# A change to a kernel

A Trainium2 kernel in raw Bass. Each change is traced through the code before it is run; then its result is given, and at the end why.

## The inputs

From the reference program:

~~~python
kernel_name = 'mk_macaron_d1_jaxref_r8_b13800'
_drawn_inputs = setup_inputs
def setup_inputs(seed: int=0):
    np.random.seed(seed)
    _w = jnp.asarray
    def _L0_attn_setup():
        import math
        import jax, jax.numpy as jnp
        import numpy as np
        HEADS = 16
        key = jax.random.key(seed)
        k1, k2, k3, k4, k5 = jax.random.split(key, 5)
        B, S, D = (2, 256, 128)
        return {'x': jax.random.normal(k1, (B, S, D), dtype=jnp.float32), 'Wqkv': jax.random.normal(k2, (3 * D, D), dtype=jnp.float32) * (1.0 / math.sqrt(D)), 'bqkv': jax.random.normal(k3, (3 * D,), dtype=jnp.float32) * 0.02, 'Wo': jax.random.normal(k4, (D, D), dtype=jnp.float32) * (1.0 / math.sqrt(D)), 'bo': jax.random.normal(k5, (D,), dtype=jnp.float32) * 0.02}
    _L0_attn_in = _L0_attn_setup()
    def _L0_ffn_setup():
        import jax, jax.numpy as jnp
        import numpy as np
        D_MODEL = 128
        D_MLP = 512
        N_EXPERTS = 8
        TOP_K = 2
        BATCH = 1
        POS = 256
        key = jax.random.key(seed)
        k0, k1, k2, k3, k4 = jax.random.split(key, 5)
        s = 0.02
        x = jax.random.normal(k0, (BATCH, POS, D_MODEL), jnp.float32)
        W_gate = jax.random.normal(k1, (D_MODEL, N_EXPERTS), jnp.float32) * s
        We_gate = jax.random.normal(k2, (N_EXPERTS, D_MODEL, D_MLP), jnp.float32) * s
        We_in = jax.random.normal(k3, (N_EXPERTS, D_MODEL, D_MLP), jnp.float32) * s
        We_out = jax.random.normal(k4, (N_EXPERTS, D_MLP, D_MODEL), jnp.float32) * s
        return {'x': x, 'W_gate': W_gate, 'We_gate': We_gate, 'We_in': We_in, 'We_out': We_out}
    _L0_ffn_in = _L0_ffn_setup()
    _d = {'L0_attn_x': _L0_attn_in['x'], 'L0_attn_Wqkv': _L0_attn_in['Wqkv'], 'L0_attn_bqkv': _L0_attn_in['bqkv'], 'L0_attn_Wo': _L0_attn_in['Wo'], 'L0_attn_bo': _L0_attn_in['bo'], 'L0_ffn_W_gate': _L0_ffn_in['W_gate'], 'L0_ffn_We_gate': _L0_ffn_in['We_gate'], 'L0_ffn_We_in': _L0_ffn_in['We_in'], 'L0_ffn_We_out': _L0_ffn_in['We_out']}
    _x0 = _d['L0_attn_x']
    _d['L0_attn_x'] = jax.random.normal(jax.random.fold_in(jax.random.key(seed), 1), (4, 512, 128), dtype=_x0.dtype)
    del _x0
    return _d
def setup_inputs(seed=0):
    import zlib
    import numpy as np
    out = dict(_drawn_inputs(seed))
    spreads = {}
    factors = {'L0_attn_bqkv': 5.671,
     'L0_attn_bo': 2.837,
     'L0_ffn_W_gate': 8.0,
     'L0_ffn_We_gate': 7.041,
     'L0_ffn_We_in': 7.02,
     'L0_ffn_We_out': 7.017}
    for name, (base, spread) in spreads.items():
        noise = np.random.default_rng([zlib.crc32(name.encode()), seed]).standard_normal(out[name].shape)
        drawn = base * np.exp(spread * noise) if base else spread * noise
        out[name] = jnp.asarray(drawn.astype(out[name].dtype))
    for name, factor in factors.items():
        out[name] = (out[name] * factor).astype(out[name].dtype)
    return out
~~~

## The kernel

This version passes the check below. Parts that the changes do not touch are left out, as marked.

~~~python
import concourse.bass as bass
from concourse import mybir
from contextlib import ExitStack
B, S, D = 4, 512, 128
HEADS, HD = 16, 8
F, E = 512, 8
P = 128
TILES = B * S // P
SLOTS = -(-(2 * TILES + E - 1) // 4) * 4
BLK = S // HEADS
NB = P // BLK
G = D // HD
GC = P // BLK
NC = G // GC
KROWS = 3 * HD
WE = 3072
EPS = 1e-5
def tile_no(it, c):
    return c if it is None else it * 4 + c
def half_no(it, c):
    return c // 2 if it is None else it * 2 + c // 2
def quarter_no(it, c):
    return c // 4 if it is None else it + c // 4
def wait(eng, sem, value):
    if isinstance(value, int) and value <= 0:
        return
    eng.wait_ge(sem, value)
def wait_apart(eng, sem, value, ready):
    value = value if isinstance(value, int) else eng.snap(value)
    eng.wait_ge(ready, 1)
    eng.wait_ge(sem, value)
def macaron_kernel(nc, x_in, w_gate_up, w_down, w_att, w_router, b_qk, b_v, b_o, out,
                   slot_x, slot_y, qk_hop, max_hop, att_hop):
    f32, f32r, bf16 = mybir.dt.float32, mybir.dt.float32r, mybir.dt.bfloat16
    i32, u32 = mybir.dt.int32, mybir.dt.uint32
    ALU = mybir.AluOpType
    ACT = mybir.ActivationFunctionType
    X = mybir.AxisListType.X
    ds = bass.ds
    ctx = ExitStack()
    with ctx:
        def sb(name, shape, dt=f32):
            return ctx.enter_context(nc.sbuf_tensor(name, shape, dt))
        def ps(name, shape):
            return ctx.enter_context(nc.psum_tensor(name, shape, f32))
        def sem(name):
            return ctx.enter_context(nc.semaphore(name))
        x_sb = sb("x_sb", [P, TILES, D])
        w_exp = sb("w_exp", [P, E, WE], f32r)
        big = sb("big", [P, 8192])
        stack = sb("stack", [P, 4096], f32r)
        xn_v = sb("xn_v", [P, TILES * D])
        qz = sb("qz", [P, NB, S], f32r)
        kz = sb("kz", [P, NB, S], f32r)
        xT_split = sb("xT_split", [P, 512], f32r)
# ... lines 56 to 62 left out
        ident = sb("ident", [P, P])
# ... lines 64 to 67 left out
        slot_j = sb("slot_j", [1, SLOTS])
        before = sb("before", [P, E, E])
        halves = sb("halves", [P, 3, TILES])
        carrier = sb("carrier", [P, 1])
        st6 = sb("st6", [P, TILES + 1, 6])
        mv = sb("mv", [P, TILES + 1, 2])
        rs = sb("rs", [P, TILES + 1, 4])
# ... lines 75 to 92 left out
        posf = sb("posf", [P, TILES, 2])
        pos = sb("pos", [P, TILES, 2], u32)
        wts = sb("wts", [P, TILES, 2])
        pos_now = sb("pos_now", [P, 2, 2], u32)
        yg = sb("yg", [P, 2, 2, D])
        xn_t = sb("xn_t", [P, 2, D])
        xa_f = sb("xa_f", [P, P])
# ... lines 100 to 110 left out
        cmp = o_sb[:, 2 * P:3 * P].rearrange("p (e n) -> p e n", e=E)
        yB = oB
        xn_all = xn_v[:, :].rearrange("p (n d) -> p n d", n=TILES)
        v_st = xn_v[:, :].rearrange("p (r b c d) -> p r b c d", r=4, b=NB, c=NC)
        stage = big[:, 0:4 * 1536].rearrange("p (r c) -> p r c", r=4)
        zeros = big[:, 6144:7168]
        xg = big[:, 0:512].rearrange("p (r c) -> p r c", r=4)
        s_act = big[:, 512:1536].rearrange("p (r c) -> p r c", r=2)
        h_act = big[:, 1536:2560].rearrange("p (r c) -> p r c", r=2)
        y_out = big[:, 2560:2816].rearrange("p (r c) -> p r c", r=2)
        prob = big[:, :].rearrange("p (a b c s) -> p a b c s", a=2, b=NB, c=2)
        hT_h = stack[:, 0:1024].rearrange("p (r c) -> p r c", r=2)
        hT_l = stack[:, 1024:2048].rearrange("p (r c) -> p r c", r=2)
# ... lines 124 to 127 left out
        def q_st(r):
            return stack[:, 1024 * r:1024 * r + S]
        def k_st(r):
            return stack[:, 1024 * r + S:1024 * r + 2 * S]
# ... lines 132 to 135 left out
        PVB = ps("PVB", [P, 512])
        MISC = ps("MISC", [P, 512])
        SB = [S0, S1]
        ST = [ST0, ST1]
# ... lines 140 to 142 left out
        xg_p = PVB[:, 0:P]
        y_p = MISC[:, 0:2 * D]
        logit_p = MISC[:, 256:512].rearrange("p (k h e) -> p k h e", k=TILES, h=2)
        x_loaded, small_loaded, w_raw = sem("x_loaded"), sem("small_loaded"), [sem(f"w_raw{i}") for i in range(4)]
        zero_ready, zeroed, hop_init = sem("zero_ready"), sem("zeroed"), sem("hop_init")
        stack_ready, pads_ready = sem("stack_ready"), sem("pads_ready")
        a_qz, a_kz, v_ones = [sem(f"a_qz{b}") for b in range(NB)], sem("a_kz"), sem("v_ones")
        const_ready, pool_step = sem("const_ready"), sem("pool_step")
        w_hi_done, w_lo_done = sem("w_hi_done"), sem("w_lo_done")
        small_hi, small_done = sem("small_hi"), sem("small_done")
        dve_step = sem("dve_step")
        class Phase:
            def __init__(self, f):
# ... lines 156 to 158 left out
                    sem(f"xhi_{f}"), sem(f"xlo_{f}"), sem(f"logit_{f}"), sem(f"lgB_{f}"))
                self.lg, self.gap, self.exp2, self.sel = (
                    sem(f"lg_{f}"), sem(f"gap_{f}"), sem(f"exp2_{f}"), sem(f"sel_{f}"))
                self.rank, self.pos, self.slotw, self.sent = (
                    sem(f"rank_{f}"), sem(f"pos_{f}"), sem(f"slotw_{f}"), sem(f"sent_{f}"))
                self.xgT, self.xgh, self.xgl, self.gate = (
                    sem(f"xgT_{f}"), sem(f"xgh_{f}"), sem(f"xgl_{f}"), sem(f"gate_{f}"))
                self.up, self.silu, self.h, self.hT = (
                    sem(f"up_{f}"), sem(f"silu_{f}"), sem(f"h_{f}"), sem(f"hT_{f}"))
                self.hTh, self.hTl, self.outp, self.yB = (
                    sem(f"hTh_{f}"), sem(f"hTl_{f}"), sem(f"outp_{f}"), sem(f"yB_{f}"))
                self.y, self.half, self.combined, self.pos_now = (
                    sem(f"y_{f}"), sem(f"half_{f}"), sem(f"combined_{f}"), sem(f"pos_now_{f}"))
                self.xg = [sem(f"xg{r}_{f}") for r in range(4)]
                self.stored = [sem(f"stored{r}_{f}") for r in range(2)]
                self.gathered = [sem(f"gathered{r}_{f}") for r in range(2)]
        ffn = [Phase(0), Phase(1)]
        a_stats, a_rstd, a_xn, a_xT, a_xah, a_xal = map(sem, (
            "a_stats", "a_rstd", "a_xn", "a_xT", "a_xah", "a_xal"))
# ... lines 178 to 183 left out
        a_st, a_exp, a_pv, a_o = sem("a_st"), sem("a_exp"), sem("a_pv"), sem("a_o")
# ... lines 185 to 187 left out
        stored_out = sem("stored_out")
        a_pool_step, a_ob, a_bn, a_rec = map(sem, ("a_pool_step", "a_ob", "a_bn", "a_rec"))
        class Steps:
            def __init__(self, eng, s):
                self.eng, self.s, self.n = eng, s, 0
            def link(self, ins):
                self.n += 1
                ins.then_inc(self.s, 1)
                self.eng.wait_ge(self.s, self.n)
        def sync_program(sp):
            sp.dma_start(x_sb[:, :, :], x_in.rearrange("(n p) d -> p n d", p=P)).then_inc(x_loaded, 16)
            sp.dma_start(w_small[:, :], w_att).then_inc(small_loaded, 16)
            sp.dma_start(bqk_sb[:, :], b_qk).then_inc(small_loaded, 16)
            sp.dma_start(bv_sb[:, :], b_v).then_inc(small_loaded, 16)
            sp.dma_start(bo_sb[:, :], b_o).then_inc(small_loaded, 16)
            def expert_weights(e):
                r = e % 4
                wait(sp, w_lo_done, e - 3)
                sp.dma_start(stage[:, r, 0:1024].rearrange("p (k f) -> p k f", k=2),
                             w_gate_up[e:e + 1].rearrange("e k p f -> p (e k) f")).then_inc(w_raw[r], 16)
                sp.dma_start(stage[:, r, 1024:1536].rearrange("p (c d) -> p c d", c=4),
                             w_down[e:e + 1].rearrange("e (c p) d -> p (e c) d", p=P)).then_inc(w_raw[r], 16)
            for e in range(4):
                expert_weights(e)
            sp.wait_ge(stack_ready, 1)
            for r in range(2):
                sp.dma_start(qk_hop[r].rearrange("k p s -> p k s"),
                             stack[:, 0:2 * S].rearrange("p (k s) -> p k s", k=2).bitcast(f32)).then_inc(hop_init, 16)
            sp.wait_ge(zero_ready, 1)
            for a in range(0, SLOTS, 8):
                sp.dma_start(slot_x[a * P:(a + 8) * P, :].rearrange("(n p) d -> p n d", p=P),
                             zeros.rearrange("p (n d) -> p n d", d=D)).then_inc(zeroed, 16)
            for e in range(4, E):
                expert_weights(e)
            sp.wait_ge(hop_init, 32)
            slots_sp(sp, 0)
            attention_sp(sp)
            slots_sp(sp, 1)
            q = ffn[1]
            with sp.Fori(0, TILES // 4) as it:
                sp.wait_ge(q.combined, it * 4 + 4)
                sp.dma_start(out.rearrange("(n p) d -> p n d", p=P)[:, ds(it * 4, 4), :],
                             x_sb[:, ds(it * 4, 4), :]).then_inc(stored_out, 16)
            sp.wait_ge(stored_out, 16 * (TILES // 4))
        def slots_sp(sp, f):
            q = ffn[f]
            def load(it, c):
                j, r = tile_no(it, c), c % 4
                wait(sp, q.xgT, j - 3 if not isinstance(j, int) or j >= 4 else 0)
                sp.dma_start(xg[:, r, :], slot_x[ds(j * P, P), :]).then_inc(q.xg[r], 16)
            def store(it, c):
                j, r = tile_no(it, c), c % 2
                sp.wait_ge(q.y, j + 1)
                sp.dma_start(slot_y[ds(j * P, P), :], y_out[:, r, :]).then_inc(q.stored[r], 16)
            sp.wait_ge(q.sent, 16 * 2 * TILES)
            if f == 0:
                sp.wait_ge(w_lo_done, E)
            else:
                sp.wait_ge(a_pv, 2 * TILES)
            ahead = 7
            for c in range(ahead):
                load(None, c)
            with sp.Fori(0, SLOTS // 4 - 2) as it:
                for c in range(4):
                    load(it, c + ahead)
                    store(it, c)
            for c in range(SLOTS - 8, SLOTS):
                if c + ahead < SLOTS:
                    load(None, c + ahead)
                store(None, c)
        def attention_sp(sp):
            def qk_write(it, c):
                n = tile_no(it, c)
                sp.wait_ge(a_qkl, n + 1)
                rows = qk_hop[c % 2].rearrange("k (b r) (g t) -> k (r g) b t", b=NB, g=G)
                for k, part, h in ((0, 0, 0), (0, 1, 1), (0, 2, 0), (1, 0, 0), (1, 1, 0), (1, 2, 1)):
                    sp.dma_start(rows[k, P * part:P * (part + 1)],
                                 qk_hl[:, k, h, :].rearrange("p (b t) -> p b t", t=BLK).bitcast(f32)).then_inc(a_hop, 16)
            def qk_read(it, c):
                n, r = tile_no(it, c), c % 4
                sp.wait_ge(a_hop, n * 96 + 96)
                wait(sp, a_st, n * 8 - 24 if not isinstance(n, int) or n >= 4 else 0)
                sp.dma_start(stack[:, 1024 * r:1024 * (r + 1)].rearrange("p (k s) -> p k s", k=2).bitcast(f32),
                             qk_hop[c % 2].rearrange("k p s -> p k s")).then_inc(a_stacked[r], 16)
            def fill_qz(it, c, b):
                n = tile_no(it, c)
                wait(sp, a_s, n * 16 + NC * b - 12)
                sp.dma_start(qz[32 * b:32 * b + KROWS, b, :].bitcast(f32), qk_hop[c % 2, 0, 32 * b:32 * b + KROWS, :])\
                    .then_inc(a_qz[b], 16)
            def max_write(it, c):
                if it is not None or c > 0:
                    sp.wait_ge(a_mrow[(c - 1) % 4], quarter_no(it, c - 1) * 64 + 64)
                sp.wait_ge(a_negm, tile_no(it, c) + 1)
                sp.dma_start(max_hop, neg_m[:, :].bitcast(f32)).then_inc(a_mhop, 16)
            def max_read(it, c):
                n, r = tile_no(it, c), c % 4
                sp.wait_ge(a_mhop, n * 16 + 16)
                for b in range(NB):
                    row = 32 * b + KROWS
                    sp.dma_start(q_st(r)[row:row + 1, :].bitcast(f32),
                                 max_hop[NC * b:NC * (b + 1), :].rearrange("(o a) s -> o (a s)", o=1))\
                        .then_inc(a_mrow[r], 16)
            def out_hop(it, c):
                n = tile_no(it, c)
                sp.wait_ge(a_o, n + 1)
                sp.dma_start(att_hop, o_sb[:, :]).then_inc(a_ohop, 16)
                sp.wait_ge(a_ohop, n * 16 + 16)
                wait(sp, a_vals, n)
                src = att_hop.rearrange("(b k d) (g t) -> k (d g) b t", b=NB, k=4, g=G)
                for k in range(2):
                    sp.dma_start(nd[:, k, :].rearrange("p (b t) -> p b t", b=NB), src[k]).then_inc(a_nd, 16)
            def turn(it, c):
                ok = lambda n: it is not None or 0 <= n < TILES
                if ok(c + 2):
                    fill_qz(it, c + 2, 3)
                if ok(c + 3):
                    qk_write(it, c + 3)
                if ok(c + 1):
                    max_write(it, c + 1)
                if ok(c + 1):
                    max_read(it, c + 1)
                if ok(c + 3):
                    qk_read(it, c + 3)
                if ok(c - 1):
                    out_hop(it, c - 1)
                if ok(c + 3):
                    for b in range(3):
                        fill_qz(it, c + 3, b)
            for_turns(sp, turn)
        def for_turns(eng, turn):
            for c in range(-4, 2):
                turn(None, c)
            with eng.Fori(0, 2) as it:
                for c in range(2, 6):
                    turn(it, c)
            for c in range(10, TILES + 2):
                turn(None, c)
        def gpsimd_program(pool):
# ... lines 326 to 339 left out
                      allow_small_or_imprecise_dtypes=True)
            pool.iota(thr[:, :], pattern=[[P, TILES]], base=0, channel_multiplier=0,
                      allow_small_or_imprecise_dtypes=True)
            pool.iota(slot_j[:, :], pattern=[[1, SLOTS]], base=0, channel_multiplier=0,
                      allow_small_or_imprecise_dtypes=True).then_inc(const_ready, 1)
            pool.wait_ge(const_ready, 1)
            for f in range(2):
                if f == 0:
                    rstd_pool(pool, st, f, 0)
                rstd_pool(pool, st, f, 1)
                if f == 0:
                    pool.memset(stack[:, 0:S].bitcast(f32), 0.0)
                    pool.memset(stack[:, S:2 * S].bitcast(f32), 1.0).then_inc(stack_ready, 1)
                    pool.memset(zeros, 0.0).then_inc(zero_ready, 1)
                    pool.memset(qz[:, :, :].bitcast(f32), 0.0)
                    pool.memset(kz[:, :, :].bitcast(f32), 0.0).then_inc(pads_ready, 1)
                    pool.wait_ge(zeroed, 16 * (SLOTS // 8))
                scatter_pool(pool, f)
                if f == 0:
                    attention_pool(pool, st)
            q = ffn[1]
            for r in range(2):
                pool.wait_ge(q.stored[r], 16 * SLOTS // 2)
            for c in range(2):
                gather(pool, 1, c, 1, c)
            with pool.Fori(1, TILES // 2) as it:
                for c in range(2):
                    gather(pool, 1, it * 2 + c, it + 1, c)
        def rstd_chain(pool, link, m, r):
            c = [halves[:, k, 0:m.shape[1]] for k in range(3)]
            link(pool.tensor_tensor(out=r[:, :, 1], in0=m[:, :, 1], in1=c[2], op=ALU.add))
            link(pool.tensor_tensor(out=r[:, :, 0], in0=r[:, :, 1], in1=c[0], op=ALU.pow))
            link(pool.tensor_tensor(out=r[:, :, 2], in0=r[:, :, 0], in1=r[:, :, 0], op=ALU.mult))
            link(pool.tensor_tensor(out=r[:, :, 2], in0=r[:, :, 2], in1=r[:, :, 1], op=ALU.mult))
            link(pool.tensor_tensor(out=r[:, :, 2], in0=r[:, :, 2], in1=c[0], op=ALU.mult))
            link(pool.tensor_tensor(out=r[:, :, 2], in0=r[:, :, 2], in1=c[1], op=ALU.add))
            return pool.tensor_tensor(out=r[:, :, 3], in0=r[:, :, 2], in1=r[:, :, 0], op=ALU.mult)
        GROUPS = TILES // 4
        BATCHES = ((0, GROUPS - 1), (GROUPS - 1, GROUPS))
        def rstd_pool(pool, st, f, batch):
            q = ffn[f]
            first, last = BATCHES[batch]
            pool.wait_ge(q.stats, last)
            rstd_chain(pool, st.link, mv[:, 4 * first:4 * last, :], rs[:, 4 * first:4 * last, :]).then_inc(q.rstd, 1)
        def scatter_pool(pool, f):
            q = ffn[f]
            pool.wait_ge(q.pos, 1)
            for n in range(TILES):
                for k in range(2):
                    pool.indirect_dma_start(slot_x, bass.IndirectOffsetOnAxis(ap=pos[:, n, k:k + 1], axis=0),
                                            xn_all[:, n, :], None).then_inc(q.sent, 16)
        def gather(pool, f, n, turn_no, r):
            q = ffn[f]
            wait(pool, q.combined, n - 1)
            pool.tensor_copy(out=pos_now[:, r, :], in_=pos[:, ds(n, 1), :].rearrange("p a k -> p (a k)"))\
                .then_inc(q.pos_now, 1)
            pool.wait_ge(q.pos_now, n + 1)
            pool.tensor_tensor(out=carrier[:, :], in0=halves[:, 0, 0:1], in1=halves[:, 0, 0:1], op=ALU.add)
            for k in range(2):
                pool.indirect_dma_start(yg[:, r, k, :], None, slot_y,
                                        bass.IndirectOffsetOnAxis(ap=pos_now[:, r, k:k + 1], axis=0))\
                    .then_inc(q.gathered[r], 16)
        def attention_pool(pool, st):
            q = ffn[0]
            pool.wait_ge(q.sent, 16 * 2 * TILES)
            pool.memset(v_st[:, :, :, :, :], 1.0).then_inc(v_ones, 1)
            for r in range(2):
                pool.wait_ge(q.stored[r], 16 * SLOTS // 2)
            def rest(it, c):
                n = tile_no(it, c)
                pool.wait_ge(a_stats, n + 1)
                steps = [0]
                def link(ins):
                    steps[0] += 1
                    ins.then_inc(a_pool_step, 1)
                    pool.wait_ge(a_pool_step, n * 6 + steps[0])
                rstd_chain(pool, link, mv[:, TILES:TILES + 1, :], rs[:, TILES:TILES + 1, :]).then_inc(a_rstd, 1)
            def normalise(it, c):
                n = tile_no(it, c)
                pool.wait_ge(a_rec, n + 1)
                wait(pool, a_vl, n)
                pool.tensor_tensor(out=vals[:, :], in0=nd[:, 0, :], in1=nd[:, 1, :], op=ALU.mult).then_inc(a_vals, 1)
            def residual(it, c):
                n = tile_no(it, c)
                pool.wait_ge(a_oA, n + 1)
                xt = x_sb[:, ds(n, 1), :].rearrange("p a d -> p (a d)")
                pool.tensor_tensor(out=oA[:, :], in0=oA[:, :], in1=bo_sb[:, :], op=ALU.add).then_inc(a_ob, 1)
                pool.wait_ge(a_ob, n + 1)
                pool.tensor_tensor(out=xt, in0=xt, in1=oA[:, :], op=ALU.add).then_inc(a_x, 1)
            def turn(it, c):
                ok = lambda n: it is not None or 0 <= n < TILES
                if it is None and c == TILES:
                    rstd_pool(pool, st, 1, 0)
                if ok(c - 2):
                    normalise(it, c - 2)
                if ok(c + 4):
                    rest(it, c + 4)
                if ok(c - 2):
                    residual(it, c - 2)
                if ok(c + 5):
                    gather(pool, 0, tile_no(it, c + 5), half_no(it, c + 5) + 1, (c + 5) % 2)
            gather(pool, 0, 0, 1, 0)
            for_turns(pool, turn)
        def scalar_program(act):
            act.wait_ge(small_loaded, 64)
            act.activation(w_qk[:, :, 0, :], w_small[:, 0:2 * D].rearrange("p (k d) -> p k d", k=2), ACT.Copy).then_inc(small_hi, 1)
            act.activation(w_o[:, 0:D], w_small[:, 2 * D:3 * D], ACT.Copy).then_inc(small_hi, 1)
            act.activation(w_r[:, 0:E], w_small[:, 4 * D:4 * D + E], ACT.Copy).then_inc(small_hi, 1)
            for f in range(2):
                if f == 0:
                    split_act(act, f, 0)
                split_act(act, f, 1)
                route_act(act, f)
                if f == 0:
                    with act.Fori(0, E // 4) as it:
                        for r in range(4):
                            act.wait_ge(w_raw[r], it * 32 + 32)
                            we = w_exp[:, ds(it * 4 + r, 1), :].rearrange("p a c -> p (a c)")
                            act.activation(we[:, 0:2048].rearrange("p (k h f) -> p k h f", k=2, h=2)[:, :, 0, :],
                                           stage[:, r, 0:1024].rearrange("p (k f) -> p k f", k=2), ACT.Copy)
                            act.activation(we[:, 2048:3072].rearrange("p (c h d) -> p c h d", c=4, h=2)[:, :, 0, :],
                                           stage[:, r, 1024:1536].rearrange("p (c d) -> p c d", c=4), ACT.Copy).then_inc(w_hi_done, 1)
                slots_act(act, f)
                if f == 0:
                    attention_act(act)
# ... lines 465 to 577 left out
        def vector_program(dve):
            st = Steps(dve, dve_step)
            for f in range(2):
# ... lines 581 to 592 left out
                else:
                    dve.wait_ge(a_x, TILES)
                    stats_dve(dve, st, GROUPS - 1).then_inc(ffn[1].stats, 1)
                norm_dve(dve, f, 1)
                route_dve(dve, st, f)
# ... lines 598 to 609 left out
                if f == 0:
                    attention_dve(dve, st)
            q = ffn[1]
            with dve.Fori(0, TILES // 2) as it:
                for c in range(2):
                    for k in range(2):
                        combine(dve, 1, it * 2 + c, it + 1, c, k)
        def combine(dve, f, n, turn_no, r, k):
            q = ffn[f]
            if k == 0:
                dve.wait_ge(q.gathered[r], turn_no * 32)
            else:
                dve.wait_ge(q.half, n + 1)
            xt = x_sb[:, ds(n, 1), :].rearrange("p a d -> p (a d)")
            w = wts[:, ds(n, 1), :].rearrange("p a k -> p (a k)")
            dve.scalar_tensor_tensor(out=xt, in0=yg[:, r, k, :], scalar=w[:, k:k + 1], in1=xt, op0=ALU.mult, op1=ALU.add)\
                .then_inc(q.combined if k else q.half, 1)
        def stats_dve(dve, st, i):
            for k in range(4):
                ins = dve.bn_stats(st6[:, 4 * i + k, :], x_sb[:, 4 * i + k, :])
            st.link(ins)
            for k in range(4):
                ins = dve.bn_aggr(mv[:, 4 * i + k, :], st6[:, 4 * i + k, :])
            return ins
        def norm_dve(dve, f, batch):
# ... lines 635 to 637 left out
            for i in range(first, last + 1):
                if i < last:
                    for k in range(4):
                        n = 4 * i + k
                        ins = dve.tensor_scalar(out=xn_all[:, n, :], in0=x_sb[:, n, :], scalar1=mv[:, n, 0:1],
                                                scalar2=rs[:, n, 3:4], op0=ALU.subtract, op1=ALU.mult)
                    ins.then_inc(q.xn, 1)
                if i > first:
                    r = (i - 1) % 2
                    dve.wait_ge(q.xhi, i)
                    dve.tensor_tensor(xr_l[r], SB[r][:, :], xr_h[r].bitcast(f32), ALU.subtract).then_inc(q.xlo, 1)
        def route_dve(dve, st, f):
            q = ffn[f]
            link = st.link
            dve.wait_ge(q.lgB, 1)
            dve.tensor_tensor(lg[:, :, :], logit_p[:, :, 0, :], lgB[:, :, :], ALU.add).then_inc(q.lg, 1)
            dve.wait_ge(q.lg, 1)
            te = [P, TILES, E]
# ... lines 656 to 667 left out
            dve.tensor_tensor(e2[:, :], m2[:, :], m1[:, :], ALU.subtract).then_inc(q.gap, 1)
            dve.tensor_tensor(sel[:, :, :], one1[:, :, :], one2[:, :, :], ALU.add).then_inc(q.sel, 1)
            dve.wait_ge(q.exp2, 1)
            link(dve.tensor_scalar(out=kk[:, :], in0=e2[:, :], scalar1=1.0, scalar2=2.0, op0=ALU.add, op1=ALU.mult))
# ... lines 672 to 719 left out
            def combined(it, c, k):
                combine(dve, 0, tile_no(it, c), half_no(it, c) + 1, c % 2, k)
            def stats(it, c):
                n = tile_no(it, c)
                wait_apart(dve, ffn[0].combined, n + 1, const_ready)
                dve.bn_stats(st6[:, TILES, :], x_sb[:, ds(n, 1), :].rearrange("p a d -> p (a d)")).then_inc(a_bn, 1)
            def moments(it, c):
                wait_apart(dve, a_bn, tile_no(it, c) + 1, const_ready)
                dve.bn_aggr(mv[:, TILES, :], st6[:, TILES, :]).then_inc(a_stats, 1)
# ... lines 729 to 760 left out
            def reciprocals(it, c):
                n = tile_no(it, c)
                dve.wait_ge(a_nd, n * 32 + 32)
                dve.reciprocal(nd[:, 1, :], nd[:, 1, :]).then_inc(a_rec, 1)
# ... lines 765 to 814 left out
        def logits_pe(pe, f, batch):
            q = ffn[f]
            first, last = BATCHES[batch]
            for i in range(first, last + 1):
                if i < last:
                    pe.wait_ge(q.xn, i + 1)
                    wait(pe, q.xlo, i - 1)
                    for k in range(4):
                        ins = pe.transpose(SB[i % 2][:, P * k:P * (k + 1)], xn_all[:, 4 * i + k, :], ident[:, :])
                    ins.then_inc(q.xT, 1)
                if i > first:
                    pe.wait_ge(q.xlo, i)
# ... lines 827 to 834 left out
        def route_pe(pe, f):
# ... lines 836 to 844 left out
            for n in range(TILES):
                ins = pe.matmul(MISC[:, P:P + E], ones_b[:, :], flat[:, E * n:E * n + E], start=(n == 0), stop=(n == TILES - 1))
            ins.then_inc(q.rank, 1)
        def slots_pe(pe, f):
            q = ffn[f]
            pe.wait_ge(q.slotw, 1)
            pe.wait_ge(w_lo_done, E)
            flat = w_exp[:, :, :].rearrange("p e c -> p (e c)")
            w_col = {}
            def turn(it, c):
# ... lines 855 to 864 left out
                    wait(pe, q.xgl, j + 1)
                if ok(c + 1):
                    pe.wait_ge(q.xg[(c + 1) % 4], quarter_no(it, c + 1) * 16 + 16)
                    pe.transpose(xg_p, xg[:, (c + 1) % 4, :], ident[:, :]).then_inc(q.xgT, 1)
                if ok(c):
                    xh, xl = xg_h[:, c % 2, :], xg_l[:, c % 2, :]
                    for dst, free, done, base in ((gate_p[c % 2], q.silu, q.gate, 0), (up_p[c % 2], q.h, q.up, 1024)):
                        wait(pe, free, j - 1)
                        pe.matmul(dst, xh, flat[:, ds(w_up + base, F)], start=True, stop=False)
                        pe.matmul(dst, xh, flat[:, ds(w_up + (base + F), F)], start=False, stop=False)
                        pe.matmul(dst, xl, flat[:, ds(w_up + base, F)], start=False, stop=True).then_inc(done, 1)
                if ok(c - 1):
                    pe.wait_ge(q.h, j)
# ... lines 878 to 893 left out
            def cols(t, b, c=None):
                t = t[:, b, :]
                return t if c is None else t[:, P * c:P * (c + 1)]
# ... lines 897 to 1002 left out
_OUT_SHAPE = (B, S, D)
def kernel(**inputs):
# ... lines 1005 to 1026 left out
    aps = {k: nc.dram_tensor(k, v.shape, f32, kind="ExternalInput").ap() for k, v in arrays.items()}
    out = nc.dram_tensor("out", (B * S, D), f32, kind="ExternalOutput").ap()
    scratch = [nc.dram_tensor(n, s, f32, kind="Internal").ap() for n, s in (
        ("slot_x", (SLOTS * P, D)), ("slot_y", (SLOTS * P, D)), ("qk_hop", (2, 2, P, S)),
        ("max_hop", (NB * NC, P)), ("att_hop", (P, S)))]
    macaron_kernel(nc, aps["in_x"], aps["in_w_gate_up"], aps["in_w_down"], aps["in_w_att"], None,
                   aps["in_b_qk"], aps["in_b_v"], aps["in_b_o"], out, *scratch)
    r = run(nc, [arrays], core_ids=[0])
    return r.results[0]["out"].reshape(_OUT_SHAPE)
~~~

## The check

Each version is built for the chip and then run in the instruction-level simulator with its race detector on. The run must end, and the outputs must be finite and agree with the reference within bounds. A version can fail by a data race, a semaphore race, a deadlock, NaN or inf, wrong values, a read of memory that it has not written, or a refusal by the build. The simulator fills memory that was never written with NaN and refuses most reads of bytes that still belong to an earlier tile.

## Change 1, to the kernel above

~~~diff
--- before.py
+++ after.py
@@ -15,6 +15,8 @@
 KROWS = 3 * HD
 WE = 3072
 EPS = 1e-5
+ROW = D + 2
+DUMP = 2 * B * S
 def tile_no(it, c):
     return c if it is None else it * 4 + c
 def half_no(it, c):
@@ -30,7 +32,7 @@
     eng.wait_ge(ready, 1)
     eng.wait_ge(sem, value)
 def macaron_kernel(nc, x_in, w_gate_up, w_down, w_att, w_router, b_qk, b_v, b_o, out,
-                   slot_x, slot_y, qk_hop, max_hop, att_hop):
+                   slot_x, y_tok, qk_hop, max_hop, att_hop):
     f32, f32r, bf16 = mybir.dt.float32, mybir.dt.float32r, mybir.dt.bfloat16
     i32, u32 = mybir.dt.int32, mybir.dt.uint32
     ALU = mybir.AluOpType
@@ -49,7 +51,7 @@
         w_exp = sb("w_exp", [P, E, WE], f32r)
         big = sb("big", [P, 8192])
         stack = sb("stack", [P, 4096], f32r)
-        xn_v = sb("xn_v", [P, TILES * D])
+        xn_v = sb("xn_v", [P, TILES * ROW])
         qz = sb("qz", [P, NB, S], f32r)
         kz = sb("kz", [P, NB, S], f32r)
         xT_split = sb("xT_split", [P, 512], f32r)
@@ -68,7 +70,7 @@
         slot_j = sb("slot_j", [1, SLOTS])
         before = sb("before", [P, E, E])
         halves = sb("halves", [P, 3, TILES])
-        carrier = sb("carrier", [P, 1])
+        carrier = sb("carrier", [P, 4])
         st6 = sb("st6", [P, TILES + 1, 6])
         mv = sb("mv", [P, TILES + 1, 2])
         rs = sb("rs", [P, TILES + 1, 4])
@@ -93,7 +95,10 @@
         posf = sb("posf", [P, TILES, 2])
         pos = sb("pos", [P, TILES, 2], u32)
         wts = sb("wts", [P, TILES, 2])
-        pos_now = sb("pos_now", [P, 2, 2], u32)
+        ids = sb("ids", [P, TILES])
+        dump = sb("dump", [P, 1])
+        row_f = sb("row_f", [P, 4])
+        row_now = sb("row_now", [P, 4], u32)
         yg = sb("yg", [P, 2, 2, D])
         xn_t = sb("xn_t", [P, 2, D])
         xa_f = sb("xa_f", [P, P])
@@ -111,13 +116,14 @@
         cmp = o_sb[:, 2 * P:3 * P].rearrange("p (e n) -> p e n", e=E)
         yB = oB
         xn_all = xn_v[:, :].rearrange("p (n d) -> p n d", n=TILES)
-        v_st = xn_v[:, :].rearrange("p (r b c d) -> p r b c d", r=4, b=NB, c=NC)
+        v_st = xn_v[:, 0:TILES * D].rearrange("p (r b c d) -> p r b c d", r=4, b=NB, c=NC)
         stage = big[:, 0:4 * 1536].rearrange("p (r c) -> p r c", r=4)
-        zeros = big[:, 6144:7168]
-        xg = big[:, 0:512].rearrange("p (r c) -> p r c", r=4)
-        s_act = big[:, 512:1536].rearrange("p (r c) -> p r c", r=2)
-        h_act = big[:, 1536:2560].rearrange("p (r c) -> p r c", r=2)
-        y_out = big[:, 2560:2816].rearrange("p (r c) -> p r c", r=2)
+        zeros = big[:, 6144:6144 + 8 * ROW]
+        xg = big[:, 0:4 * ROW].rearrange("p (r c) -> p r c", r=4)
+        s_act = big[:, 1024:2048].rearrange("p (r c) -> p r c", r=2)
+        h_act = big[:, 2048:3072].rearrange("p (r c) -> p r c", r=2)
+        y_out = big[:, 3072:3328].rearrange("p (r c) -> p r c", r=2)
+        y_all = big[:, 4096:8192].rearrange("p (n k d) -> p n k d", n=TILES, k=2)
         prob = big[:, :].rearrange("p (a b c s) -> p a b c s", a=2, b=NB, c=2)
         hT_h = stack[:, 0:1024].rearrange("p (r c) -> p r c", r=2)
         hT_l = stack[:, 1024:2048].rearrange("p (r c) -> p r c", r=2)
@@ -144,8 +150,7 @@
         y_p = MISC[:, 0:2 * D]
         logit_p = MISC[:, 256:512].rearrange("p (k h e) -> p k h e", k=TILES, h=2)
         x_loaded, small_loaded, w_raw = sem("x_loaded"), sem("small_loaded"), [sem(f"w_raw{i}") for i in range(4)]
-        zero_ready, zeroed, hop_init = sem("zero_ready"), sem("zeroed"), sem("hop_init")
-        stack_ready, pads_ready = sem("stack_ready"), sem("pads_ready")
+        init_ready, zeroed, hop_init = sem("init_ready"), [sem("zeroed0"), sem("zeroed1")], sem("hop_init")
         a_qz, a_kz, v_ones = [sem(f"a_qz{b}") for b in range(NB)], sem("a_kz"), sem("v_ones")
         const_ready, pool_step = sem("const_ready"), sem("pool_step")
         w_hi_done, w_lo_done = sem("w_hi_done"), sem("w_lo_done")
@@ -159,19 +164,21 @@
                     sem(f"xhi_{f}"), sem(f"xlo_{f}"), sem(f"logit_{f}"), sem(f"lgB_{f}"))
                 self.lg, self.gap, self.exp2, self.sel = (
                     sem(f"lg_{f}"), sem(f"gap_{f}"), sem(f"exp2_{f}"), sem(f"sel_{f}"))
-                self.rank, self.pos, self.slotw, self.sent = (
-                    sem(f"rank_{f}"), sem(f"pos_{f}"), sem(f"slotw_{f}"), sem(f"sent_{f}"))
+                self.rank, self.pos, self.slotw = (
+                    sem(f"rank_{f}"), sem(f"pos_{f}"), sem(f"slotw_{f}"))
                 self.xgT, self.xgh, self.xgl, self.gate = (
                     sem(f"xgT_{f}"), sem(f"xgh_{f}"), sem(f"xgl_{f}"), sem(f"gate_{f}"))
                 self.up, self.silu, self.h, self.hT = (
                     sem(f"up_{f}"), sem(f"silu_{f}"), sem(f"h_{f}"), sem(f"hT_{f}"))
                 self.hTh, self.hTl, self.outp, self.yB = (
                     sem(f"hTh_{f}"), sem(f"hTl_{f}"), sem(f"outp_{f}"), sem(f"yB_{f}"))
-                self.y, self.half, self.combined, self.pos_now = (
-                    sem(f"y_{f}"), sem(f"half_{f}"), sem(f"combined_{f}"), sem(f"pos_now_{f}"))
+                self.y, self.half, self.combined = (
+                    sem(f"y_{f}"), sem(f"half_{f}"), sem(f"combined_{f}"))
                 self.xg = [sem(f"xg{r}_{f}") for r in range(4)]
                 self.stored = [sem(f"stored{r}_{f}") for r in range(2)]
-                self.gathered = [sem(f"gathered{r}_{f}") for r in range(2)]
+                self.gathered = [sem(f"gathered{r}_{f}") for r in range(2 + 2 * f)]
+                self.sent = [sem(f"sent{r}_{f}") for r in range(3)]
+                self.id_sum, self.row_now, self.second = sem(f"id_sum_{f}"), sem(f"row_now_{f}"), sem(f"second_{f}")
         ffn = [Phase(0), Phase(1)]
         a_stats, a_rstd, a_xn, a_xT, a_xah, a_xal = map(sem, (
             "a_stats", "a_rstd", "a_xn", "a_xT", "a_xah", "a_xal"))
@@ -209,53 +216,62 @@
                              w_down[e:e + 1].rearrange("e (c p) d -> p (e c) d", p=P)).then_inc(w_raw[r], 16)
             for e in range(4):
                 expert_weights(e)
-            sp.wait_ge(stack_ready, 1)
+            sp.wait_ge(init_ready, 1)
             for r in range(2):
                 sp.dma_start(qk_hop[r].rearrange("k p s -> p k s"),
                              stack[:, 0:2 * S].rearrange("p (k s) -> p k s", k=2).bitcast(f32)).then_inc(hop_init, 16)
-            sp.wait_ge(zero_ready, 1)
-            for a in range(0, SLOTS, 8):
-                sp.dma_start(slot_x[a * P:(a + 8) * P, :].rearrange("(n p) d -> p n d", p=P),
-                             zeros.rearrange("p (n d) -> p n d", d=D)).then_inc(zeroed, 16)
+            sp.wait_ge(init_ready, 2)
+            zero_slots(sp, 0)
             for e in range(4, E):
                 expert_weights(e)
+            zero_slots(sp, 1)
             sp.wait_ge(hop_init, 32)
             slots_sp(sp, 0)
             attention_sp(sp)
             slots_sp(sp, 1)
             q = ffn[1]
-            with sp.Fori(0, TILES // 4) as it:
-                sp.wait_ge(q.combined, it * 4 + 4)
-                sp.dma_start(out.rearrange("(n p) d -> p n d", p=P)[:, ds(it * 4, 4), :],
-                             x_sb[:, ds(it * 4, 4), :]).then_inc(stored_out, 16)
-            sp.wait_ge(stored_out, 16 * (TILES // 4))
+            for r in range(2):
+                sp.wait_ge(q.stored[r], 16 * SLOTS // 2)
+            for i in range(4):
+                for k in range(2):
+                    sp.dma_start(y_all[:, 4 * i:4 * i + 4, k, :],
+                                 y_tok[k * B * S + 4 * i * P:k * B * S + 4 * (i + 1) * P, :].rearrange("(n p) d -> p n d", p=P))\
+                        .then_inc(q.gathered[i], 16)
+            for i in range(4):
+                sp.wait_ge(q.combined, 4 * i + 4)
+                sp.dma_start(out.rearrange("(n p) d -> p n d", p=P)[:, 4 * i:4 * i + 4, :],
+                             x_sb[:, 4 * i:4 * i + 4, :]).then_inc(stored_out, 16)
+            sp.wait_ge(stored_out, 16 * 4)
+        def zero_slots(sp, f):
+            for a in range(0, SLOTS, 8):
+                sp.dma_start(slot_x[f][a * P:(a + 8) * P, :].rearrange("(n p) d -> p n d", p=P),
+                             zeros.rearrange("p (n d) -> p n d", d=ROW)).then_inc(zeroed[f], 16)
         def slots_sp(sp, f):
             q = ffn[f]
             def load(it, c):
                 j, r = tile_no(it, c), c % 4
-                wait(sp, q.xgT, j - 3 if not isinstance(j, int) or j >= 4 else 0)
-                sp.dma_start(xg[:, r, :], slot_x[ds(j * P, P), :]).then_inc(q.xg[r], 16)
-            def store(it, c):
-                j, r = tile_no(it, c), c % 2
-                sp.wait_ge(q.y, j + 1)
-                sp.dma_start(slot_y[ds(j * P, P), :], y_out[:, r, :]).then_inc(q.stored[r], 16)
-            sp.wait_ge(q.sent, 16 * 2 * TILES)
+                free = j - 3 if not isinstance(j, int) or j >= 4 else 0
+                wait(sp, q.xgT, free)
+                wait(sp, q.row_now, free)
+                sp.dma_start(xg[:, r, :], slot_x[f][ds(j * P, P), :]).then_inc(q.xg[r], 16)
+            for r in range(3):
+                sp.wait_ge(q.sent[r], 16 * (TILES if r == 2 else TILES // 2))
             if f == 0:
                 sp.wait_ge(w_lo_done, E)
+                sp.wait_ge(zeroed[1], 16 * (SLOTS // 8))
             else:
                 sp.wait_ge(a_pv, 2 * TILES)
-            ahead = 7
-            for c in range(ahead):
+            for c in range(4):
                 load(None, c)
-            with sp.Fori(0, SLOTS // 4 - 2) as it:
+            with sp.Fori(0, SLOTS // 4 - 1) as it:
                 for c in range(4):
-                    load(it, c + ahead)
-                    store(it, c)
-            for c in range(SLOTS - 8, SLOTS):
-                if c + ahead < SLOTS:
-                    load(None, c + ahead)
-                store(None, c)
+                    load(it, c + 4)
         def attention_sp(sp):
+            def results(it, c):
+                n, r = tile_no(it, c), c % 2
+                wait(sp, ffn[0].combined, n - 1)
+                sp.dma_start(yg[:, r, :, :], y_tok[0:DUMP, :].rearrange("(k n p) d -> n p k d", k=2, p=P)[ds(n, 1)]
+                             .rearrange("n p k d -> p (n k) d")).then_inc(ffn[0].gathered[r], 16)
             def qk_write(it, c):
                 n = tile_no(it, c)
                 sp.wait_ge(a_qkl, n + 1)
@@ -300,6 +316,8 @@
                 ok = lambda n: it is not None or 0 <= n < TILES
                 if ok(c + 2):
                     fill_qz(it, c + 2, 3)
+                if ok(c + 5):
+                    results(it, c + 5)
                 if ok(c + 3):
                     qk_write(it, c + 3)
                 if ok(c + 1):
@@ -313,6 +331,9 @@
                 if ok(c + 3):
                     for b in range(3):
                         fill_qz(it, c + 3, b)
+            for r in range(2):
+                sp.wait_ge(ffn[0].stored[r], 16 * SLOTS // 2)
+            results(None, 0)
             for_turns(sp, turn)
         def for_turns(eng, turn):
             for c in range(-4, 2):
@@ -340,6 +361,9 @@
                       allow_small_or_imprecise_dtypes=True)
             pool.iota(thr[:, :], pattern=[[P, TILES]], base=0, channel_multiplier=0,
                       allow_small_or_imprecise_dtypes=True)
+            pool.iota(ids[:, :], pattern=[[P, TILES]], base=-DUMP, channel_multiplier=1,
+                      allow_small_or_imprecise_dtypes=True)
+            pool.memset(dump[:, :], float(DUMP))
             pool.iota(slot_j[:, :], pattern=[[1, SLOTS]], base=0, channel_multiplier=0,
                       allow_small_or_imprecise_dtypes=True).then_inc(const_ready, 1)
             pool.wait_ge(const_ready, 1)
@@ -349,22 +373,15 @@
                 rstd_pool(pool, st, f, 1)
                 if f == 0:
                     pool.memset(stack[:, 0:S].bitcast(f32), 0.0)
-                    pool.memset(stack[:, S:2 * S].bitcast(f32), 1.0).then_inc(stack_ready, 1)
-                    pool.memset(zeros, 0.0).then_inc(zero_ready, 1)
+                    pool.memset(stack[:, S:2 * S].bitcast(f32), 1.0).then_inc(init_ready, 1)
+                    pool.memset(zeros, 0.0).then_inc(init_ready, 1)
                     pool.memset(qz[:, :, :].bitcast(f32), 0.0)
-                    pool.memset(kz[:, :, :].bitcast(f32), 0.0).then_inc(pads_ready, 1)
-                    pool.wait_ge(zeroed, 16 * (SLOTS // 8))
+                    pool.memset(kz[:, :, :].bitcast(f32), 0.0)
+                pool.wait_ge(zeroed[f], 16 * (SLOTS // 8))
                 scatter_pool(pool, f)
+                slots_pool(pool, f)
                 if f == 0:
                     attention_pool(pool, st)
-            q = ffn[1]
-            for r in range(2):
-                pool.wait_ge(q.stored[r], 16 * SLOTS // 2)
-            for c in range(2):
-                gather(pool, 1, c, 1, c)
-            with pool.Fori(1, TILES // 2) as it:
-                for c in range(2):
-                    gather(pool, 1, it * 2 + c, it + 1, c)
         def rstd_chain(pool, link, m, r):
             c = [halves[:, k, 0:m.shape[1]] for k in range(3)]
             link(pool.tensor_tensor(out=r[:, :, 1], in0=m[:, :, 1], in1=c[2], op=ALU.add))
@@ -383,28 +400,56 @@
             rstd_chain(pool, st.link, mv[:, 4 * first:4 * last, :], rs[:, 4 * first:4 * last, :]).then_inc(q.rstd, 1)
         def scatter_pool(pool, f):
             q = ffn[f]
+            if f == 1:
+                pool.wait_ge(a_pv, 2 * TILES)
+            pool.tensor_copy(out=xn_all[:, :, D:D + 1], in_=ids[:, :].unsqueeze(2))
+            pool.memset(xn_all[:, :, D + 1:ROW], 0.0).then_inc(q.second, 1)
+            pool.wait_ge(q.second, 1)
             pool.wait_ge(q.pos, 1)
-            for n in range(TILES):
-                for k in range(2):
-                    pool.indirect_dma_start(slot_x, bass.IndirectOffsetOnAxis(ap=pos[:, n, k:k + 1], axis=0),
-                                            xn_all[:, n, :], None).then_inc(q.sent, 16)
-        def gather(pool, f, n, turn_no, r):
-            q = ffn[f]
-            wait(pool, q.combined, n - 1)
-            pool.tensor_copy(out=pos_now[:, r, :], in_=pos[:, ds(n, 1), :].rearrange("p a k -> p (a k)"))\
-                .then_inc(q.pos_now, 1)
-            pool.wait_ge(q.pos_now, n + 1)
-            pool.tensor_tensor(out=carrier[:, :], in0=halves[:, 0, 0:1], in1=halves[:, 0, 0:1], op=ALU.add)
             for k in range(2):
-                pool.indirect_dma_start(yg[:, r, k, :], None, slot_y,
-                                        bass.IndirectOffsetOnAxis(ap=pos_now[:, r, k:k + 1], axis=0))\
-                    .then_inc(q.gathered[r], 16)
+                for h in range(2):
+                    tiles = slice(8 * h, 8 * h + 8)
+                    if k == 1:
+                        pool.wait_ge(q.sent[h], 16 * 8)
+                        pool.memset(xn_all[:, tiles, D + 1:ROW], float(B * S)).then_inc(q.second, 1)
+                        pool.wait_ge(q.second, h + 2)
+                    for n in range(8 * h, 8 * h + 8):
+                        pool.indirect_dma_start(slot_x[f], bass.IndirectOffsetOnAxis(ap=pos[:, n, k:k + 1], axis=0),
+                                                xn_all[:, n, :], None).then_inc(q.sent[2 if k else h], 16)
+        def slots_pool(pool, f):
+            q = ffn[f]
+            def rows(it, c):
+                j, r = tile_no(it, c), c % 4
+                pool.wait_ge(q.xg[r], quarter_no(it, c) * 16 + 16)
+                pool.tensor_tensor(out=row_f[:, r:r + 1], in0=xg[:, r, D:D + 1], in1=xg[:, r, D + 1:ROW], op=ALU.add)\
+                    .then_inc(q.id_sum, 1)
+                pool.wait_ge(q.id_sum, j * 2 + 1)
+                pool.tensor_tensor(out=row_f[:, r:r + 1], in0=row_f[:, r:r + 1], in1=dump[:, :], op=ALU.add)\
+                    .then_inc(q.id_sum, 1)
+                pool.wait_ge(q.id_sum, j * 2 + 2)
+                pool.tensor_copy(out=row_now[:, r:r + 1], in_=row_f[:, r:r + 1]).then_inc(q.row_now, 1)
+            def send(it, c):
+                j, r = tile_no(it, c), c % 4
+                pool.wait_ge(q.y, j + 1)
+                pool.tensor_tensor(out=carrier[:, r:r + 1], in0=halves[:, 0, 0:1], in1=halves[:, 0, 0:1], op=ALU.add)
+                pool.indirect_dma_start(y_tok, bass.IndirectOffsetOnAxis(ap=row_now[:, r:r + 1], axis=0),
+                                        y_out[:, c % 2, :], None).then_inc(q.stored[c % 2], 16)
+            for c in range(4):
+                rows(None, c)
+            with pool.Fori(0, SLOTS // 4 - 1) as it:
+                for c in range(4):
+                    send(it, c)
+                    pool.wait_ge(q.stored[c % 2], half_no(it, c) * 16 + 16)
+                    rows(it, c + 4)
+            pool.wait_ge(q.row_now, SLOTS)
+            for c in range(SLOTS - 4, SLOTS):
+                if c > SLOTS - 4:
+                    pool.wait_ge(q.stored[(c - 1) % 2], (c - 1) // 2 * 16 + 16)
+                send(None, c)
         def attention_pool(pool, st):
-            q = ffn[0]
-            pool.wait_ge(q.sent, 16 * 2 * TILES)
+            for r in range(3):
+                pool.wait_ge(ffn[0].sent[r], 16 * (TILES if r == 2 else TILES // 2))
             pool.memset(v_st[:, :, :, :, :], 1.0).then_inc(v_ones, 1)
-            for r in range(2):
-                pool.wait_ge(q.stored[r], 16 * SLOTS // 2)
             def rest(it, c):
                 n = tile_no(it, c)
                 pool.wait_ge(a_stats, n + 1)
@@ -436,9 +481,6 @@
                     rest(it, c + 4)
                 if ok(c - 2):
                     residual(it, c - 2)
-                if ok(c + 5):
-                    gather(pool, 0, tile_no(it, c + 5), half_no(it, c + 5) + 1, (c + 5) % 2)
-            gather(pool, 0, 0, 1, 0)
             for_turns(pool, turn)
         def scalar_program(act):
             act.wait_ge(small_loaded, 64)
@@ -610,19 +652,18 @@
                 if f == 0:
                     attention_dve(dve, st)
             q = ffn[1]
-            with dve.Fori(0, TILES // 2) as it:
-                for c in range(2):
-                    for k in range(2):
-                        combine(dve, 1, it * 2 + c, it + 1, c, k)
+            for n in range(TILES):
+                for k in range(2):
+                    combine(dve, 1, n, 2, n // 4, k)
         def combine(dve, f, n, turn_no, r, k):
             q = ffn[f]
             if k == 0:
-                dve.wait_ge(q.gathered[r], turn_no * 32)
+                dve.wait_ge(q.gathered[r], turn_no * 16)
             else:
                 dve.wait_ge(q.half, n + 1)
             xt = x_sb[:, ds(n, 1), :].rearrange("p a d -> p (a d)")
             w = wts[:, ds(n, 1), :].rearrange("p a k -> p (a k)")
-            dve.scalar_tensor_tensor(out=xt, in0=yg[:, r, k, :], scalar=w[:, k:k + 1], in1=xt, op0=ALU.mult, op1=ALU.add)\
+            dve.scalar_tensor_tensor(out=xt, in0=yg[:, r, k, :] if f == 0 else y_all[:, ds(n, 1), k, :].rearrange("p a d -> p (a d)"), scalar=w[:, k:k + 1], in1=xt, op0=ALU.mult, op1=ALU.add)\
                 .then_inc(q.combined if k else q.half, 1)
         def stats_dve(dve, st, i):
             for k in range(4):
@@ -639,7 +680,7 @@
                 if i < last:
                     for k in range(4):
                         n = 4 * i + k
-                        ins = dve.tensor_scalar(out=xn_all[:, n, :], in0=x_sb[:, n, :], scalar1=mv[:, n, 0:1],
+                        ins = dve.tensor_scalar(out=xn_all[:, n, 0:D], in0=x_sb[:, n, :], scalar1=mv[:, n, 0:1],
                                                 scalar2=rs[:, n, 3:4], op0=ALU.subtract, op1=ALU.mult)
                     ins.then_inc(q.xn, 1)
                 if i > first:
@@ -820,7 +861,7 @@
                     pe.wait_ge(q.xn, i + 1)
                     wait(pe, q.xlo, i - 1)
                     for k in range(4):
-                        ins = pe.transpose(SB[i % 2][:, P * k:P * (k + 1)], xn_all[:, 4 * i + k, :], ident[:, :])
+                        ins = pe.transpose(SB[i % 2][:, P * k:P * (k + 1)], xn_all[:, 4 * i + k, 0:D], ident[:, :])
                     ins.then_inc(q.xT, 1)
                 if i > first:
                     pe.wait_ge(q.xlo, i)
@@ -865,7 +906,7 @@
                     wait(pe, q.xgl, j + 1)
                 if ok(c + 1):
                     pe.wait_ge(q.xg[(c + 1) % 4], quarter_no(it, c + 1) * 16 + 16)
-                    pe.transpose(xg_p, xg[:, (c + 1) % 4, :], ident[:, :]).then_inc(q.xgT, 1)
+                    pe.transpose(xg_p, xg[:, (c + 1) % 4, 0:D], ident[:, :]).then_inc(q.xgT, 1)
                 if ok(c):
                     xh, xl = xg_h[:, c % 2, :], xg_l[:, c % 2, :]
                     for dst, free, done, base in ((gate_p[c % 2], q.silu, q.gate, 0), (up_p[c % 2], q.h, q.up, 1024)):
@@ -1027,9 +1068,9 @@
     aps = {k: nc.dram_tensor(k, v.shape, f32, kind="ExternalInput").ap() for k, v in arrays.items()}
     out = nc.dram_tensor("out", (B * S, D), f32, kind="ExternalOutput").ap()
     scratch = [nc.dram_tensor(n, s, f32, kind="Internal").ap() for n, s in (
-        ("slot_x", (SLOTS * P, D)), ("slot_y", (SLOTS * P, D)), ("qk_hop", (2, 2, P, S)),
+        ("slot_x0", (SLOTS * P, ROW)), ("slot_x1", (SLOTS * P, ROW)), ("y_tok", (DUMP + P, D)), ("qk_hop", (2, 2, P, S)),
         ("max_hop", (NB * NC, P)), ("att_hop", (P, S)))]
     macaron_kernel(nc, aps["in_x"], aps["in_w_gate_up"], aps["in_w_down"], aps["in_w_att"], None,
-                   aps["in_b_qk"], aps["in_b_v"], aps["in_b_o"], out, *scratch)
+                   aps["in_b_qk"], aps["in_b_v"], aps["in_b_o"], out, scratch[0:2], *scratch[2:])
     r = run(nc, [arrays], core_ids=[0])
     return r.results[0]["out"].reshape(_OUT_SHAPE)
~~~

### Trace

1. The diff, hunk by hunk.
- Constants: `ROW` = 130, `DUMP` = 4096. `slot_y` becomes `y_tok`.
- `xn_v` grows to 16*130. `carrier` becomes [P,4]. `ids`, `dump`, `row_f`, `row_now` replace `pos_now`.
- Views in `big`: `zeros` 6144:7184, `xg` 0:520, `s_act` 1024:2048, `h_act` 2048:3072, `y_out` 3072:3328, `y_all` 4096:8192. `v_st` = `xn_v[0:2048]`.
- Semaphores: `init_ready`, `zeroed[2]`, `sent[3]`, `id_sum`, `row_now`, `second`, and `gathered` with 2 or 4 entries. `pads_ready`, `stack_ready` and `zero_ready` are removed.
- SP: `zero_slots` runs twice; the stores are removed; `load` also waits on `row_now`; `results` and the `y_all` loads are new.
- Pool: iota `ids`, memset `dump`, a rewritten scatter, a new `slots_pool`; `gather` is removed.
- DVE `combine` counts change. DVE and PE slices are cut to `0:D`.
- DRAM: `slot_x0`, `slot_x1` [5120,130]; `y_tok` [4224,128].

2. Constants. TILES = 16. SLOTS = ceil(39/4)*4 = 40. SBUF grows by about 200 bytes per partition; the total cannot be formed. `pads_ready` is deleted and no printed line waits on it. Any use in `fill_kz` or the other hidden functions is left out.

3. Row numbers. `ids[p,n]` = -4096 + 128n + p. Column D+1 holds 0 for k=0 and 2048 for k=1. Adding `dump` gives 128n+p, or 2048+128n+p, which matches `(k n p)` in `results`. An unfilled slot row holds zeros, and `pool.memset(dump[:, :], float(DUMP))` puts 4096 in every partition. Every unfilled row of a slot therefore maps to row 4096, which is in bounds (4224 rows).

Are there such rows? The slots hold 40*128 = 5120 rows and 4096 are filled, so at least 1024 rows are empty, whatever the routing. A `send` of an empty or partly filled slot names row 4096 many times in one indirect DMA. The Trainium skill, DMA: Bandwidth & Descriptors, says that indices must be unique within one scatter, because each duplicate's write goes out on its own. `y_tok` has P spare rows, but `dump` has no per-partition term to use them. No printed line reads row 4096: `results` reads `y_tok[0:DUMP]` and `y_all` reads below 4096. The values are unharmed; the unordered writes to one row remain a suspected DRAM race. Between sends, `pool.wait_ge(q.stored[c % 2], half_no(it, c) * 16 + 16)` orders each send before the next: j=0 waits 16 on stored[0], j=3 waits 32 on stored[1], and j=35 waits 288.

4. The tail of `slots_pool`. `pool.wait_ge(q.row_now, SLOTS)`, then send(36), a wait on stored[0] for 304, send(37), and so on. send(36) follows the loop's wait on send 35. The counts agree, with 320 per semaphore at the end.

5. `row_now` in the loop. `rows` writes `row_now[:, r]` with `.then_inc(q.row_now, 1)`. `send(it, c)` reads it as the DMA offset after `pool.wait_ge(q.y, j + 1)` alone. Pool never waits on `q.row_now` inside the loop. Is there an indirect chain?
- `q.y` ≥ j+1 implies PE handled slot j and waited on `q.xg` for slots up to j+3 (as far as there are slots).
- SP's load(m) waits `q.row_now` ≥ m-3, which covers rows 0..m-4 only.
- To cover rows(j), load j+4 would have to precede y(j). But rows(j+4) needs load j+4, and PE's printed lookahead is `c + 1`. The semaphore chain does not reach the write.

First case: rows(0..3), then send(0). The copy into `row_now[:,0]` is followed on Pool by the waits on `id_sum` 3, 4, ... of later instructions. The Trainium skill, GPSIMD Engine Reference, says each core starts the next instruction when it finishes its share and that completion gates only semaphore waiters. A later completion is not stated to cover an earlier write. The removed `gather` had `pool.wait_ge(q.pos_now, n + 1)` exactly here, and the tail has its equivalent; the loop has none. This is a suspected read-after-write race, though a detector that takes in-order completion from the later waited `id_sum` would accept it. For send(3), send-side waits and rows(4..6) intervene with `id_sum` waits. The overwrite by rows(j+4) is closed by the `stored` wait. The rewrite of `row_f[:, r]` against the earlier copy's read does not have this weakness: load(j+4) waits `row_now` ≥ j+1, and rows(j+4) waits for that load.

6. `carrier[:, r]` is rewritten every fourth send with no semaphore on the write; `id_sum` waits lie between. The risk is of the same kind as step 5, write after write.

7. Scatter. The copy into column D has no increment; the memset after it increments `q.second` and Pool waits 1. The scatter DMA reads both columns, so the copy is covered only by in-order completion. For k=1: wait `sent[h]` 128, memset, wait `second` 2 then 3; these counts agree. SP waits 128, 128, 256. In f=1 the columns alias `v_st`; `pool.wait_ge(a_pv, 2 * TILES)` precedes the writes. Column writes do not overlap DVE's `0:D`. In f=0, `v_st` memset covers bytes of `xn_all`, after the three `sent` waits.

8. `zeros` at 6144:7184 is clear of `stage` (0:6144). The second `zero_slots` reads it; `prob` later overwrites it. SP waits `zeroed[1]` ≥ 80 before the loads of phase 0, and attention depends on those loads. Pool waits `zeroed[f]` ≥ 80 before scattering. Closed.

9. Loads. load(j) waits `xgT` ≥ j-3 and `row_now` ≥ j-3; rows(j-4) finishing implies its reads of `xg` were done, through the `id_sum` waits. Deadlock check: load(8) needs rows(4), which needs send(0) and `y` ≥ 1, which needs loads up to 3. No cycle. The `xg[r]` increment for j+4 follows Pool's and PE's waits on j.

10. Combine counts. f=0: one DMA per tile, so tile n waits (n//2+1)*16; results(n) waits `combined` ≥ n-1, freeing `yg[r]`. f=1: `turn_no` 2 gives 32 on `gathered[n//4]`, which receives two DMAs. `y_all` aliases `prob`, and SP has waited `a_pv` in `slots_sp`. Phase 1 sends into `y_tok` follow the combines of phase 0 through `a_x` and `q.y`. The old wait on `stored` in `attention_pool` is gone, yet `prob` overlaps `y_out`; SP waits on `stored` before `results`, on which attention depends. The evacuation wait on `stored` in `slots_dve` is left out; the counts are unchanged.

11. Weighing. The counts, indices and deadlock checks close, and values should be right. Two faults stay open. The first met is the offset read of `row_now[:, 0]` in send(0), with no wait on `q.row_now`. The second, certain to occur for any routing, is the repeated destination row 4096 inside one scatter. Both belong to the class of unordered accesses. A pass needs the detector to accept both. The forecast is a data race.

Verdict before the run: it fails with a data race (chance of passing: 40 in 100).

### Result

The version passed the check.

## Why change 1 passed

A near version failed with a data race:

~~~text
RaceCondition: Single-core race (core 0)
READ(row_now) without proper synchronization with prior op WRITE(row_now) which is Pool instruction #266, but this READ is only synchronized with Pool instructions through #265.
Prior Instruction I-1079 :  PL TensorCopy wait:S[id_sum_0]>=R[Pool_tmp_1076] out=[dt.uint32@row_now_set+3:[[4, 128], [1, 1]]] in=[dt.float32@row_f_set+3:[[4, 128], [1, 1]]]  update:S[row_now_0]++1
[cut]
~~~

From that version to this one:

~~~diff
--- before.py
+++ after.py
@@ -442,4 +442,5 @@
                     pool.wait_ge(q.stored[c % 2], half_no(it, c) * 16 + 16)
                     rows(it, c + 4)
+            pool.wait_ge(q.row_now, SLOTS)
             for c in range(SLOTS - 4, SLOTS):
                 if c > SLOTS - 4:
~~~

The riskiest access is the offset read `row_now[:, r:r + 1]` in `send`. The deciding rule comes from the message's wording, "synchronized with Pool instructions through #265": the detector counts a wait on one Pool compute instruction as covering all earlier ones. Inside the loop, the copy of rows(j) is followed by the `id_sum` waits of rows(j+1) before send(j), so it is covered. This holds for send(0) through send(38).

rows(39) has no successor, and the tail's `stored` waits are on DMA completions, which did not cover it in the near version. Only `pool.wait_ge(q.row_now, SLOTS)` covers its copy. Without that line the near version reports the TensorCopy into `row_now_set+3`, #266, one past the add that the last `id_sum_0` wait reaches. The reader is cut from the message; the added line stands after the loop, and the only printed read of column 3 after it is send(39), since 39 % 4 = 3; `row_now_0` names phase 0.

For the chip, the Trainium skill, GPSIMD Engine Reference, says a Pool instruction completes only once all eight cores are done and its writes have landed. That fits the rule but was not run.

The passing version keeps the repeated row 4096, and the detector did not report it. The page cited in step 3 also says one writer's data stays in a repeated row. No printed line reads that row (chip: not run).

The trace in hindsight. Step 5 went wrong and step 11 built on it. Step 5 wrote "a detector that takes in-order completion from the later waited `id_sum` would accept it", yet kept the suspicion on "A later completion is not stated to cover an earlier write". It assumed that each write needs a wait on its own semaphore. The passing code showed otherwise: `stats_dve` links only the last of four `bn_stats`, and `norm_dve` increments `q.xn` on the last of four instructions. On Pool itself, `stack_ready` was incremented only by the second of two memsets whose bytes SP then reads. Listing the waits between rows(j) and send(j) would have left only j = 39 bare, which the line quoted in step 4 closes. Step 11's "The first met is the offset read of `row_now[:, 0]` in send(0)" is false. The same rule closes the doubts in steps 6 and 7.

Step 3 suspected a DRAM race on the repeated row 4096 and step 11 called it an open fault; step 3 had already shown that no printed line reads it, and it was not reported. The counts 288, 304 and 320 recount correctly.

To carry over. When a Pool loop writes DMA offsets several trips ahead of their use, check for each read whether a wait on a later Pool compute instruction stands between the write and the read; in this checker that covers it. Look hardest at the last write before the tail, which has no later waited compute instruction to cover it.
